# A change to a kernel

A Trainium2 kernel in raw Bass. Each change is traced through the code before it is run; then its result is given, and at the end why.

## The inputs

From the reference program:

~~~python
kernel_name = 'mk_macaron_d1_jaxref_r8_d0baf5'
~~~

The reference program's inputs, by name, type and shape:

~~~text
L0_attn_x: float32 [4, 1024, 128]
L0_attn_w_q12: float32 [128, 256]
L0_attn_w_k12: float32 [128, 256]
L0_attn_w_v: float32 [128, 128]
L0_attn_lambda_q1: float32 [128]
L0_attn_lambda_k1: float32 [128]
L0_attn_lambda_q2: float32 [128]
L0_attn_lambda_k2: float32 [128]
L0_ffn_Wr: float32 [8, 128]
L0_ffn_br: float32 [8]
L0_ffn_W1: float32 [8, 512, 128]
L0_ffn_b1: float32 [8, 512]
L0_ffn_W2: float32 [8, 128, 512]
L0_ffn_b2: float32 [8, 128]
L0_ffn_gamma: float32 [128]
L0_ffn_beta: float32 [128]
~~~

## The kernel

This version passes the check below. Parts that the changes do not touch are left out, as marked.

~~~python
import concourse.bass as bass
from concourse import mybir
from contextlib import ExitStack
F32 = mybir.dt.float32
F32R = mybir.dt.float32r
I32 = mybir.dt.int32
ALU = mybir.AluOpType
ACT = mybir.ActivationFunctionType
AX_X = mybir.AxisListType.X
PE, DVE = mybir.EngineType.PE, mybir.EngineType.DVE
P = 128
class Steps:
# ... lines 13 to 16 left out
    def then(self, ins):
        ins.then_inc(self.sem, 1)
        self.n += 1
        self.eng.wait_ge(self.sem, self.start + self.n)
def macaron_kernel(nc, x_in, w_q12, w_k12, w_v, lq1, lk1, lq2, lk2, Wr, br, W1, b1, W2, b2, gamma, beta, out):
    BATCHES, S, D = x_in.shape
    E, F, _ = W1.shape
    TB = S // P
    NT = BATCHES * TB
    N = BATCHES * S
    FC = F // P
    PAIRS = 2 * TB
# ... lines 29 to 34 left out
    SCALE = float(D) ** -0.25
# ... lines 36 to 43 left out
    with ctx:
        def sb(name, cols, dt=F32, parts=P):
            return ctx.enter_context(nc.sbuf_tensor(name, [parts, cols], dt))
# ... lines 47 to 52 left out
        tgt = sb("tgt", NT * D)
# ... lines 54 to 58 left out
        brb = sb("brb", E)
        brt = sb("brt", E * TB)
        wrT = sb("wrT", E)
        wr = tgt[0:E, 0:D]
        b1r = tgt[0:E * FC, 6 * D:7 * D]
        qkw, wv = sb("qkw", 4 * D), sb("wv", D)
        ident, ones, upper = sb("ident", P), sb("ones", P), sb("upper", P)
# ... lines 66 to 72 stand in the diff
        G = E * TB
        lg, eq, oh1, oh2, cnt, pos, run = (sb(n, G) for n in ("lg", "eq", "oh1", "oh2", "cnt", "pos", "run"))
        first, segm = sb("first", G), sb("segm", G)
        m1, m2, kk, ex, den = (sb(n, TB) for n in ("m1", "m2", "kk", "ex", "den"))
        wts = sb("wts", NT * 2)
        slotf, slot = sb("slotf", 2 * TB), sb("slot", 2 * 2 * TB, I32)
        carry, base = sb("carry", E), sb("base", E)
        carry_i = sb("carry_i", E, I32)
# ... lines 81 to 83 left out
        weights_at = sb("weights_at", SLOTS, I32, parts=1)
        biases_at = sb("biases_at", SLOTS, I32, parts=1)
        row_of = sb("row_of", SLOTS, I32, parts=1)
        padrows = sb("padrows", ROW)
        xh, xl = sb("xh", 2 * P, F32R), sb("xl", 2 * P, F32R)
        zb = sb("zb", PAIRS * D)
        xn = sb("xn", TB * D)
# ... lines 91 to 103 left out
        eidf, offf, roff = (lent(SLOTS)[0:1, :] for _ in range(3))
        raw1, raw2 = scratch[:, 0:E * F], scratch[:, E * F:2 * E * F]
        mx, nb = sb("mx", 2 * TB), sb("nb", 2 * TB)
        l1, l2 = sb("l1", TB), sb("l2", TB)
        r1, r2, cc = sb("r1", TB), sb("r2", TB), sb("cc", TB)
# ... lines 109 to 122 stand in the diff
            "xl_ready", "h_ps", "h_sb", "hT_ps", "hT_sb", "y_ps", "y_sb", "z_used", "xn_ready",
            "xnT_ps", "xnT_sb", "proj_ps", "proj_act", "proj_dve", "v_ps", "v_sb",
            "s_ps", "nb_ready", "p_ready", "diff_ready", "dT_ps", "dT_sb", "oT_ps", "oT_sb", "o_ps",
            "values_added", "beta_added", "ss_ready", "so_ready", "x_done", "stored"))
        x_loaded = [sem(f"x_loaded{b}") for b in range(BATCHES)]
        xt_loaded = [sem(f"xt_loaded{r}") for r in range(RING)]
        rows_sent = [sem(f"rows_sent{par}") for par in range(2)]
        went_by = sem("went_by")
        z_loaded = [sem(f"z_loaded{h}") for h in range(2)]
        y_sent = [sem(f"y_sent{r}") for r in range(RING)]
        def cols(t, i, n):
            return t[:, i * n:(i + 1) * n] if isinstance(i, int) else t[:, bass.ds(i * n, n)]
        x_v = x_in.rearrange("b (p j) d -> b p (j d)", p=P)
        out_v = out.rearrange("b (p j) d -> b p (j d)", p=P)
# ... lines 137 to 143 stand in the diff
        xt_v = xt.rearrange("p (r c) -> p r c", r=RING)
        def by_expert(t):
            return t[:, :].rearrange("p (e t) -> p e t", e=E)
        def by_tile(t):
            return t[:, :].rearrange("p (e t) -> p t e", e=E)
        def over_experts(t):
            return t[:, :].unsqueeze(2).broadcast_to([P, TB, E])
        def over_tiles(t):
            return t[:, :].unsqueeze(2).broadcast_to([P, E, TB])
        def expert_offsets(eng, table, step, at, s, n):
            _, values = nc.values_load_multi_w_load_instructions(
# ... lines 155 to 161 stand in the diff
                eng.wait_ge(sem, v)
            eng.sem_inc(went_by, 1)
        block = ctx.enter_context(nc.Block())
        @block.sync
        def _(sp):
            for b in range(BATCHES):
                sp.dma_start(x[:, b * TB * D:(b + 1) * TB * D], x_v[b]).then_inc(x_loaded[b], 16)
            sp.dma_start(raw2.rearrange("d (e f) -> d e f", e=E), W2.rearrange("e d f -> d e f")).then_inc(w_loaded, 16)
            def experts(p):
                if p == 0:
                    sp.wait_ge(masks_made, 1)
# ... lines 173 to 178 left out
                for par in range(2):
                    sp.wait_ge(rows_sent[par], 16 * PAIRS * BATCHES // 2 * (p + 1))
# ... lines 181 to 214 left out
        def _(pool):
            steps = Steps(pool, pool_step)
# ... lines 217 to 219 left out
            pool.memset(nhalf[:, :], -0.5)
# ... lines 221 to 223 left out
            pool.iota(dest[:, :], [[2 * S, BATCHES], [2, TB], [1, 2]], base=0, channel_multiplier=2 * TB)
            pool.iota(base[:, :], [[REGION, E]], base=0, channel_multiplier=0, allow_small_or_imprecise_dtypes=True)
            pool.iota(first[:, :], [[-1, E], [0, TB]], base=E, channel_multiplier=0, allow_small_or_imprecise_dtypes=True)
            pool.iota(tile128[:, :], [[P, NT]], base=0, channel_multiplier=0, allow_small_or_imprecise_dtypes=True)
            steps.then(pool.iota(sidx[:, :], [[1, SLOTS]], base=0, channel_multiplier=0, allow_small_or_imprecise_dtypes=True))
            pool.affine_select(out=ident[:, :], in_=ident[:, :], compare_op=ALU.not_equal, fill=1.0, base=0,
                               pattern=[[-1, P]], channel_multiplier=1)
            pool.affine_select(out=upper[:, :], in_=upper[:, :], compare_op=ALU.is_gt, fill=0.0, base=0,
                               pattern=[[1, P]], channel_multiplier=-1)
            pool.iota(padrows[:, D:ROW].bitcast(I32), [[0, 1]], base=2 * N, channel_multiplier=1)
            steps.then(pool.affine_select(out=by_expert(segm), in_=by_expert(segm), compare_op=ALU.not_equal, fill=0.0, base=0,
                                          pattern=[[0, E], [1, TB]], channel_multiplier=0))
            pool.nop().then_inc(masks_made, 1)
# ... lines 237 to 243 stand in the diff
                    xb = x[:, b * TB * D:(b + 1) * TB * D].rearrange("p (j d) -> p j d", j=TB)
                    pool.tensor_tensor(xb, xb, betab[:, :].unsqueeze(1).broadcast_to([P, TB, D]), ALU.add).then_inc(beta_added, 1)
            def scatter(p, b, par, tiles=range(TB)):
                if tiles[0] == 0:
                    wait_apart(pool, (slots_ready, BATCHES * p + b + 1), (rows_copied, BATCHES * p + b + 1))
                for j in tiles:
                    for k in range(2):
                        pool.indirect_dma_start(rows, bass.IndirectOffsetOnAxis(slot_v[:, par, j, k:k + 1], 0),
                                                rowbuf_v[:, par, j, k, :], None).then_inc(rows_sent[par], 16)
            def experts(p):
                def send(lap, r):
                    wait_apart(pool, (y_sb, SLOTS * p + lap * RING + r + 1))
                    pool.indirect_dma_start(results, bass.IndirectOffsetOnAxis(xt_v[:, r, D:ROW].bitcast(I32), 0),
# ... lines 257 to 261 left out
            def value_scale(b, g):
                pool.wait_ge(ss_ready, GROUPS * b + g + 1)
                part = slice(g * QG, (g + 1) * QG)
                steps.then(pool.tensor_scalar(so[:, part], ss[:, part], OUT_GAIN / D, OUT_GAIN * EPS, ALU.mult, ALU.add))
                steps.then(pool.tensor_tensor(so[:, part], so[:, part], nhalf[:, 0:QG], ALU.pow))
                pool.tensor_tensor(so[:, part], so[:, part], r1[:, part], ALU.mult).then_inc(so_ready, 1)
# ... lines 268 to 296 left out
            scatter(1, BATCHES - 2, 0, range(TB // 2, TB))
            scatter(1, BATCHES - 1, 1)
            add_beta(1)
            experts(1)
            for b in range(BATCHES):
# ... lines 302 to 309 stand in the diff
            for i, l in enumerate((lq1, lk1, lq2, lk2)):
                act.dma_start(lamv[:, i:i + 1], l.rearrange("(d a) -> d a", a=1)).then_inc(small_loaded, 16)
# ... lines 312 to 318 stand in the diff
                    act.wait_ge(wT_ps, 2 * g + 1)
# ... lines 320 to 325 stand in the diff
                act.activation(rowbuf_v[:, par, :, 1, 0:D], rb, ACT.Copy)
                act.activation(cols(tgt, b, TB * D).rearrange("p (j d) -> p j d", j=TB), rb, ACT.Copy).then_inc(rows_copied, 1)
            def copy_tgtT(a, i):
                act.wait_ge(tgtT_ps, 2 * a + i + 1)
                act.activation(tgtT[:, i * 512:(i + 1) * 512], bank(7), ACT.Copy).then_inc(tgtT_sb, 1)
# ... lines 331 to 364 left out
            def copy_v(b, i):
                act.wait_ge(v_ps, 2 * b + i + 1)
                act.activation(v[:, i * 512:(i + 1) * 512], bank(7), ACT.Copy).then_inc(v_sb, 1)
# ... lines 368 to 376 left out
            def squares(b, g):
                act.wait_ge(o_ps, GROUPS * b + g + 1)
                for q in range(QG):
                    i = g * QG + q
# ... lines 381 to 387 stand in the diff
                        act.wait_ge(nb_ready, 2 * t + m + 1)
                        if m == 0 and t >= 3:
                            act.wait_ge(dT_ps, t - 2)
                        if m == 1 and t >= 2:
                            act.wait_ge(diff_ready, t - 1)
                        act.activation(pp, banks[:, 2 * m * 512:(2 * m + 2) * 512], ACT.Exp,
                                       bias=nb[:, 2 * i + m:2 * i + m + 1], scale=SCALE,
                                       accum_out=ll[:, i:i + 1]).then_inc(p_ready, 1)
                last, after = b > 0, b < BATCHES - 1
                a = BATCHES + b - 1
                for i in range(TB):
                    probabilities(i)
                    if last and i == 0:
                        dT_copy(b - 1, TB - 1)
                    if last and i == 2:
                        o_copy(b - 1, 1)
                    if last and i == 3:
                        squares(b - 1, 1)
                    if i >= 2:
# ... lines 407 to 419 stand in the diff
                    copy_proj(b + 1)
# ... lines 421 to 446 stand in the diff
            def three(o, ah, al, bh, bl):
# ... lines 448 to 456 stand in the diff
                pe.wait_ge(w_loaded, 32)
                for g in experts:
                    if g >= 2:
                        pe.wait_ge(w1_sb, g - 1)
                        pe.wait_ge(w2_sb, g - 1)
# ... lines 462 to 464 left out
                    ins.then_inc(wT_ps, 1)
                    for c in range(FC):
                        k = g * FC + c
                        ins = pe.transpose(bank(2 + g % 2, c * P, (c + 1) * P), raw2[:, k * P:(k + 1) * P], ident[:, :])
                    ins.then_inc(wT_ps, 1)
            def turn_rows(a, par, i):
# ... lines 471 to 476 stand in the diff
            def logits(a):
                pe.wait_ge(tgtT_sb, 2 * a + 2)
                lo = bank(7, 0, G).rearrange("p (e t) -> p e t", e=E)
                for j in range(TB):
                    ins = pe.matmul(lo[:, :, j], tgtT[:, j * P:(j + 1) * P], wrT[:, :], start=True, stop=True)
                ins.then_inc(logits_ps, 1)
# ... lines 483 to 486 left out
            def route(a, par):
                for i in range(2):
                    turn_rows(a, par, i)
                logits(a)
                prefix(a)
# ... lines 492 to 548 left out
            def turn_xn(b):
                pe.wait_ge(xn_ready, b + 1)
                if b:
                    pe.wait_ge(dT_sb, TB * b - 2)
                for t in range(TB):
                    ins = pe.transpose(bank(4 + t // 4, (t % 4) * P, (t % 4 + 1) * P), xn[:, t * D:(t + 1) * D], ident[:, :])
                ins.then_inc(xnT_ps, 1)
            def project(b):
                pe.wait_ge(xnT_sb, b + 1)
                for m in range(8):
# ... lines 559 to 561 left out
                    elif b:
                        pe.wait_ge(p_ready, 2 * TB * b - 1 + m // 2)
                    pe.matmul(bank(m % 4), qkw[:, (m // 2) * D:(m // 2 + 1) * D], xnT[:, h], start=True, stop=True).then_inc(proj_ps, 1)
            def project_v(b, i):
                if i:
                    pe.wait_ge(v_sb, 2 * b + 1)
# ... lines 568 to 587 left out
            def values(b, g, half):
                if half == 0:
                    pe.wait_ge(dT_sb, TB * b + (g + 1) * QG)
                    pe.wait_ge(v_sb, 2 * b + 2)
# ... lines 592 to 603 left out
            def attention(b):
                last, after = b > 0, b < BATCHES - 1
                a = BATCHES + b - 1
                pe.wait_ge(proj_act, 4 * b + 4)
                pe.wait_ge(proj_dve, 4 * b + 4)
                for i in range(TB):
                    scores(b, i)
                    if last and i == 0:
                        turn(b - 1, TB - 1)
                    if last and i in (1, 2):
                        values(b - 1, 1, i - 1)
                    if last and i == 3:
                        turn_back(b - 1, 1)
                        if b > 1:
                            pe.wait_ge(slots_ready, a)
                    if i >= 2:
                        turn(b, i - 2)
                    if i in (3, 4):
# ... lines 622 to 646 stand in the diff
                    weights(range((b - 1) * E // 2, b * E // 2))
            pe.wait_ge(lam_in, 1)
            pe.matmul(bank(5, 0, 2), ones[:, :], lamp[:, :], start=True, stop=True).then_inc(lam_ps, 1)
            pe.wait_ge(w1_sb, E)
            pe.wait_ge(w2_sb, E)
# ... lines 652 to 654 left out
            turn_xn(0)
            project(0)
            for b in range(BATCHES):
                attention(b)
            turn(BATCHES - 1, TB - 1)
# ... lines 660 to 678 stand in the diff
                dve.tensor_tensor(lamp[:, 1:2], lamv[:, 2:3], lamv[:, 3:4], ALU.mult).then_inc(lam_in, 1)
            def weights(experts):
                for g in experts:
                    dve.wait_ge(w_half, g + 1)
                    dve.tensor_tensor(w1l[:, g * F:(g + 1) * F], bank(g % 2), w1h[:, g * F:(g + 1) * F].bitcast(F32),
                                      ALU.subtract).then_inc(w1_sb, 1)
            def minus_lambda():
                dve.wait_ge(lam_exp, 1)
                steps.then(dve.tensor_tensor(nlam[:, :], lame[:, 1:2], lame[:, 0:1], ALU.subtract))
                steps.then(dve.tensor_scalar(nlam[:, :], nlam[:, :], -LAMBDA_INIT, None, ALU.add))
            def linked(ins):
                ins.then_inc(dve_step, 1)
                steps.n += 1
                wait_apart(dve, (dve_step, steps.start + steps.n))
            def tile_stats(st, src, tiles=range(TB)):
                for j in tiles:
                    ins = dve.bn_stats(st[:, j * 6:(j + 1) * 6], src(j))
                return ins
            def batch_stats(st, n):
# ... lines 698 to 708 stand in the diff
                return xn[:, j * D:(j + 1) * D]
            def x_stats(b, n):
                if n:
# ... lines 712 to 723 stand in the diff
            def choose(a):
                dve.wait_ge(lg_read, a + 1)
                for m, oh in ((m1, oh1), (m2, oh2)):
                    steps.then(dve.tensor_reduce(m[:, :], by_tile(lg), AX_X, ALU.max))
                    steps.then(dve.tensor_tensor(by_tile(eq), by_tile(lg), over_experts(m), ALU.is_equal))
                    steps.then(dve.tensor_tensor(eq[:, :], eq[:, :], first[:, :], ALU.mult))
                    steps.then(dve.tensor_reduce(kk[:, :], by_tile(eq), AX_X, ALU.max))
                    steps.then(dve.tensor_tensor(by_tile(oh), by_tile(eq), over_experts(kk), ALU.is_equal))
                    if oh is oh1:
                        steps.then(dve.scalar_tensor_tensor(lg[:, :], oh1[:, :], -3.0e38, lg[:, :], ALU.mult, ALU.add))
# ... lines 734 to 740 stand in the diff
                steps.then(dve.reciprocal(den[:, :], den[:, :]))
                dve.tensor_copy(w[:, :, 0], den[:, :])
                dve.tensor_tensor(w[:, :, 1], ex[:, :], den[:, :], ALU.mult)
                dve.wait_ge(prefix_ps, a + 1)
                steps.then(dve.tensor_tensor_scan(run[:, :], segm[:, :], bank(7, G, 2 * G), 0.0, ALU.mult, ALU.add))
                steps.then(dve.tensor_tensor(pos[:, :], run[:, :], bank(7, G, 2 * G), ALU.subtract))
                steps.then(dve.tensor_tensor(pos[:, :], pos[:, :], bank(7, 0, G), ALU.add))
                steps.then(dve.tensor_tensor(by_expert(pos), by_expert(pos), over_tiles(carry), ALU.add))
                steps.then(dve.tensor_tensor(carry[:, :], carry[:, :], by_expert(run)[:, :, TB - 1], ALU.add))
                sv = slotf[:, :].rearrange("p (t k) -> p t k", k=2)
                for k, oh in enumerate((oh1, oh2)):
# ... lines 752 to 759 stand in the diff
            def table():
                dve.tensor_copy(carry_i[:, :], carry[:, :])
                steps.then(dve.tensor_tensor(carry[:, :], carry[:, :], base[:, :], ALU.subtract))
                c1 = cmp1[:, :].rearrange("p (e t) -> p e t", e=E)
                steps.then(dve.tensor_tensor(c1, carry[0:1, :].unsqueeze(2).broadcast_to([1, E, NT]),
                                             tile128[:, :].unsqueeze(1).broadcast_to([1, E, NT]), ALU.is_gt))
                steps.then(dve.tensor_reduce(ntile[:, :], c1, AX_X, ALU.add))
                steps.then(dve.tensor_tensor_scan(tend[:, :], onesE[:, :], ntile[:, :], 0.0, ALU.mult, ALU.add))
# ... lines 768 to 770 left out
                steps.then(dve.tensor_reduce(eidf[:, :], c2, AX_X, ALU.add))
                steps.then(dve.tensor_tensor(c2, c2, ntile[:, :].unsqueeze(1).broadcast_to([1, SLOTS, E]), ALU.mult))
                steps.then(dve.tensor_reduce(offf[:, :], c2, AX_X, ALU.add))
                steps.then(dve.tensor_tensor(offf[:, :], sidx[:, :], offf[:, :], ALU.subtract))
                steps.then(dve.tensor_scalar(offf[:, :], offf[:, :], float(P), None, ALU.mult))
                steps.then(dve.scalar_tensor_tensor(roff[:, :], eidf[:, :], float(REGION), offf[:, :], ALU.mult, ALU.add))
                dve.tensor_scalar(row_of[:, :], roff[:, :], float(E * REGION), None, ALU.min)
                dve.tensor_scalar(weights_at[:, :], eidf[:, :], float(E - 1), float(F), ALU.min, ALU.mult)
                steps.then(dve.tensor_scalar(biases_at[:, :], eidf[:, :], float(E - 1), float(BIAS), ALU.min, ALU.mult))
                dve.tensor_copy(carry[:, :], base[:, :]).then_inc(table_ready, 1)
            def experts(p):
                def later(s, n):
                    return p > 0 or not isinstance(s, int) or s >= n
                def x_rest(s, u):
                    g, k = SLOTS * p + s, u % 2
                    dve.wait_ge(xh_ready, g + 1)
                    dve.tensor_tensor(xl[:, k * P:(k + 1) * P], bank(k, 0, P), xh[:, k * P:(k + 1) * P].bitcast(F32),
                                      ALU.subtract).then_inc(xl_ready, 1)
                def relu(s, u):
# ... lines 790 to 793 left out
                    for c in range(FC):
                        ins = dve.tensor_scalar(hT[:, k * F + c * P:k * F + (c + 1) * P], bank(4 + k, c * P, (c + 1) * P),
                                                biases[:, c:][:, bass.ds(b_at[u], 1)], 0.0, ALU.add, ALU.max)
                    ins.then_inc(hT_sb, 1)
                def add_b2(s, u):
# ... lines 799 to 803 left out
                    dve.tensor_tensor(ys[:, r * D:(r + 1) * D], bank(6 + k, 0, D), biases[:, FC:][:, bass.ds(b_at[u], D)], ALU.add).then_inc(y_sb, 1)
# ... lines 805 to 825 left out
            def merge_tiles(p, b, tiles):
                h = tiles[0] * 2 // TB
                dve.wait_ge(z_loaded[h], 16 * (BATCHES * p + b + 1))
                def w(j, k):
                    c = (b * TB + j) * 2 + k
                    return wts[:, c:c + 1]
                for j in tiles:
                    c = (b * TB + j) * D
                    ins = dve.scalar_tensor_tensor(xn_tile(j), zb[:, 2 * j * D:(2 * j + 1) * D], w(j, 0), tgt[:, c:c + D], ALU.mult, ALU.add)
                steps.then(ins)
                for j in tiles:
                    ins = dve.scalar_tensor_tensor(xn_tile(j), zb[:, (2 * j + 1) * D:(2 * j + 2) * D], w(j, 1), xn_tile(j), ALU.mult, ALU.add)
                if (tiles[-1] + 1) * 2 % TB == 0:
                    ins.then_inc(z_used, 1)
                    dve.wait_ge(z_used, 2 * (BATCHES * p + b) + h + 1)
                else:
                    steps.then(ins)
                return tile_stats(st_r, xn_tile, tiles)
            def merge_center(n):
                dve.wait_ge(ln_stats, n + 1)
                for j in range(TB):
                    ins = dve.scalar_tensor_tensor(xn_tile(j), xn_tile(j), mv[n % 2][:, j, 0:1], gammab[:, :], ALU.subtract, ALU.mult)
                steps.then(ins)
            def merge_add(p, b, n):
                dve.wait_ge(ln_rstd, n + 1)
                dve.wait_ge(beta_added, BATCHES * p + b + 1)
                for j in range(TB):
                    xj = x_tile(b)(j)
                    ins = dve.scalar_tensor_tensor(xj, xn_tile(j), rs[n % 2][:, j:j + 1], xj, ALU.mult, ALU.add)
                if p:
                    ins.then_inc(x_done, 1)
                    dve.wait_ge(x_done, b + 1)
                else:
                    steps.then(ins)
            def merge(p, b, n):
                for h in range(2):
                    ins = merge_tiles(p, b, range(h * TB // 2, (h + 1) * TB // 2))
                linked(ins)
# ... lines 864 to 871 stand in the diff
                    dve.tensor_copy(qk[:, m * 512:(m + 1) * 512], bank(m % 4)).then_inc(proj_dve, 1)
            def add_values(b, g):
                dve.wait_ge(so_ready, GROUPS * b + g + 1)
                for q in range(QG):
                    i = g * QG + q
                    xi = x_tile(b)(i)
                    ins = dve.scalar_tensor_tensor(xi, bank(6, q * P, (q + 1) * P), so[:, i:i + 1], xi, ALU.mult, ALU.add)
                ins.then_inc(values_added, 1)
                dve.wait_ge(values_added, GROUPS * b + g + 1)
            def attention(b, n):
                def maxima(i):
                    for m in range(2):
# ... lines 884 to 886 left out
                        dve.tensor_scalar(nb[:, c], mx[:, c], -SCALE, None, ALU.mult).then_inc(nb_ready, 1)
                def difference(i):
# ... lines 889 to 892 left out
                    steps.then(dve.tensor_scalar(cc[:, c], l1[:, c], r2[:, c], nlam[:, 0:1], ALU.mult, ALU.mult))
                    pp = p1[(TB * b + i) % 3]
                    dve.scalar_tensor_tensor(pp, p2[i % 2], cc[:, c], pp, ALU.mult, ALU.add).then_inc(diff_ready, 1)
                last, after = b > 0, b < BATCHES - 1
                a = BATCHES + b - 1
                for i in range(TB):
# ... lines 899 to 925 stand in the diff
                    choose(a)
                if after:
                    copy_proj(b + 1, (1, 3))
                difference(TB - 1)
                if after:
                    copy_proj(b + 1, (5, 7))
                add_values(b, 0)
                if last:
                    place(a, b - 1)
                return n
# ... lines 936 to 944 stand in the diff
                if 0 < b < 3:
                    weights(range((b - 1) * E // 2, b * E // 2))
            minus_lambda()
            table()
            experts(0)
# ... lines 950 to 963 stand in the diff
                merge(1, b, n + 1 + b)
_INS = ['L0_attn_x', 'L0_attn_w_q12', 'L0_attn_w_k12', 'L0_attn_w_v', 'L0_attn_lambda_q1', 'L0_attn_lambda_k1',
        'L0_attn_lambda_q2', 'L0_attn_lambda_k2', 'L0_ffn_Wr', 'L0_ffn_br', 'L0_ffn_W1', 'L0_ffn_b1', 'L0_ffn_W2',
        'L0_ffn_b2', 'L0_ffn_gamma', 'L0_ffn_beta']
# ... lines 968 to 985 left out
~~~

## The check

Each version is built for the chip and then run in the instruction-level simulator with its race detector on. The run must end, and the outputs must be finite and agree with the reference within bounds. A version can fail by a data race, a semaphore race, a deadlock, NaN or inf, wrong values, a read of memory that it has not written, or a refusal by the build. The simulator fills memory that was never written with NaN and refuses most reads of bytes that still belong to an earlier tile. The race detector takes semaphore waits and drains, with what follows from them, as order. Queue order serves between TensorE's matmuls and transposes, except in the row-tile case below; on another engine it does not order a compute instruction's write after an earlier compute instruction's read, whatever the distance. It also counts as data races, when nothing orders them, two engines on one PSUM bank and 32-partition quadrant, reads included; two matmuls from different row tiles of one tiling mode into one bank and quadrant; and two Pool instructions in which different Q7 cores both read or both write the same 16 partitions, the cores being counted from each operand's start partition. A wait on an engine's compute instruction covers its earlier compute instructions. Most reads of SBUF or PSUM bytes last written under another tensor's name are refused, padding included.

## Change 1, to the kernel above

~~~diff
--- before.py
+++ after.py
@@ -66,7 +66,7 @@
         lamv, lamp, lame, nlam = sb("lamv", 4), sb("lamp", 2), sb("lame", 2), sb("nlam", 1)
         nhalf = sb("nhalf", TB)
         st_x, st_r = sb("st_x", TB * 6), sb("st_r", TB * 6)
-        mv2, rs2 = sb("mv", 2 * TB * 2), sb("rs", 2 * TB)
+        mv2, rs2, nm2 = sb("mv", 2 * TB * 2), sb("rs", 2 * TB), sb("nm", 2 * TB)
         rowbuf = sb("rowbuf", 2 * TB * 2 * ROW)
         dest = sb("dest", NT * 2, I32)
         tgtT = sb("tgtT", TB * P)
@@ -109,14 +109,14 @@
         oT = sb("oT", QG * P)
         sq = oT
         ss, so = sb("ss", TB), sb("so", TB)
-        (w_loaded, small_loaded, masks_made, pool_step, dve_step, wT_ps, w_half, w1_sb, w2_sb, wr_ps,
+        (router_loaded, router_ready, w_loaded, small_loaded, masks_made, pool_step, dve_step, wT_ps, w_half, w1_sb, w2_sb, wr_ps,
          lam_in, lam_ps, lam_exp, ln_stats, ln_rstd, rows_ready, rows_copied, tgtT_ps, tgtT_sb, logits_ps, lg_read,
          gap_ready, gap_exp, cnt_ready, prefix_ps, slots_ready, table_ready, pads_sent,
          xT_ps, xh_ready, xl_ready, h_ps, h_sb, hT_ps, hT_sb, y_ps, y_sb,
          z_used, xn_ready, xnT_ps, xnT_sb, proj_ps, proj_act, proj_dve,
          v_ps, v_sb, s_ps, nb_ready, p_ready, diff_ready, dT_ps, dT_sb, oT_ps, oT_sb, o_ps, values_added, beta_added,
          ss_ready, so_ready, x_done, stored) = (sem(n) for n in (
-            "w_loaded", "small_loaded", "masks_made", "pool_step", "dve_step", "wT_ps", "w_half",
+            "router_loaded", "router_ready", "w_loaded", "small_loaded", "masks_made", "pool_step", "dve_step", "wT_ps", "w_half",
             "w1_sb", "w2_sb", "wr_ps", "lam_in", "lam_ps", "lam_exp", "ln_stats", "ln_rstd", "rows_ready",
             "rows_copied", "tgtT_ps", "tgtT_sb", "logits_ps", "lg_read", "gap_ready", "gap_exp", "cnt_ready",
             "prefix_ps", "slots_ready", "table_ready", "pads_sent", "xT_ps", "xh_ready",
@@ -137,7 +137,7 @@
         results_v = results.rearrange("(b p j) d -> b p (j d)", p=P, b=BATCHES)
         rowbuf_v = rowbuf[:, :].rearrange("p (a j k r) -> p a j k r", a=2, j=TB, k=2)
         mv = [mv2[:, i * 2 * TB:(i + 1) * 2 * TB].rearrange("p (j c) -> p j c", c=2) for i in range(2)]
-        rs = [rs2[:, i * TB:(i + 1) * TB] for i in range(2)]
+        rs, nm = ([t[:, i * TB:(i + 1) * TB] for i in range(2)] for t in (rs2, nm2))
         bias_v = biases[:, :].rearrange("p (e c) -> p e c", e=E)
         dest_v = dest[:, :].rearrange("p (t k) -> p t k", k=2)
         slot_v = slot[:, :].rearrange("p (a j k) -> p a j k", a=2, k=2)
@@ -155,7 +155,7 @@
                 table[0:1, s:s + n] if isinstance(s, int) else table[0:1, bass.ds(s, n)], engines=[eng], min_val=0, max_val=(E - 1) * step,
                 skip_runtime_bounds_check_because="VectorE clamps the table to the last expert")
             return {at + i: value for i, value in enumerate(values)}
-        N_SMALL = 13
+        N_SMALL = 10
         GROUPS = TB // QG
         def wait_apart(eng, *waits):
             for sem, v in waits:
@@ -237,7 +237,9 @@
             def rstd(n):
                 wait_apart(pool, (ln_stats, n + 1))
                 steps.then(pool.tensor_scalar(rs[n % 2], mv[n % 2][:, :, 1], EPS, 0.0, ALU.add, ALU.add))
-                pool.tensor_tensor(rs[n % 2], rs[n % 2], nhalf[:, :], ALU.pow).then_inc(ln_rstd, 1)
+                steps.then(pool.tensor_tensor(rs[n % 2], rs[n % 2], nhalf[:, :], ALU.pow))
+                steps.then(pool.tensor_tensor(nm[n % 2], mv[n % 2][:, :, 0], rs[n % 2], ALU.mult))
+                pool.tensor_scalar(nm[n % 2], nm[n % 2], -1.0, 0.0, ALU.mult, ALU.add).then_inc(ln_rstd, 1)
             def add_beta(p):
                 pool.wait_ge(rows_ready, BATCHES * (p + 1))
                 for b in range(BATCHES):
@@ -302,8 +304,9 @@
                 rstd(4 * BATCHES + b)
         @block.scalar
         def _(act):
-            act.dma_start(wr[:, :], Wr).then_inc(small_loaded, 16)
-            act.dma_start(brb[:, :], br.partition_broadcast(P)).then_inc(small_loaded, 16)
+            act.dma_start(wr[:, :], Wr).then_inc(router_loaded, 16)
+            act.dma_start(b1r, b1.rearrange("e (c f) -> (e c) f", f=P)).then_inc(router_loaded, 16)
+            act.dma_start(brb[:, :], br.partition_broadcast(P)).then_inc(router_loaded, 16)
             act.dma_start(qkw[:, 0:2 * D], w_q12).then_inc(small_loaded, 16)
             act.dma_start(qkw[:, 2 * D:4 * D], w_k12).then_inc(small_loaded, 16)
             act.dma_start(wv[:, :], w_v).then_inc(small_loaded, 16)
@@ -312,7 +315,6 @@
             act.dma_start(gammab[:, :], gamma.partition_broadcast(P)).then_inc(small_loaded, 16)
             act.dma_start(betab[:, :], beta.partition_broadcast(P)).then_inc(small_loaded, 16)
             act.dma_start(bias_v[:, :, FC:BIAS], b2.partition_broadcast(P)).then_inc(small_loaded, 16)
-            act.dma_start(b1r, b1.rearrange("e (c f) -> (e c) f", f=P)).then_inc(small_loaded, 16)
             act.dma_start(raw1.rearrange("f (g d) -> f g d", d=D), W1.rearrange("e (c f) d -> f (e c) d", f=P)).then_inc(w_loaded, 16)
             def weights(experts):
                 for g in experts:
@@ -320,6 +322,19 @@
                     act.activation(w1h[:, g * F:(g + 1) * F], bank(g % 2), ACT.Copy).then_inc(w_half, 1)
                     act.wait_ge(wT_ps, 2 * g + 2)
                     act.activation(w2T[:, g * F:(g + 1) * F], bank(2 + g % 2), ACT.Copy).then_inc(w2_sb, 1)
+            def normalise(dst, b, n):
+                act.wait_ge(ln_rstd, n + 1)
+                for j in range(TB):
+                    c = (b * TB + j) * D
+                    ins = act.activation(dst(j), x[:, c:c + D], ACT.Identity, scale=rs[n % 2][:, j:j + 1], bias=nm[n % 2][:, j:j + 1])
+                return ins
+            def make_rows(p, b, n):
+                par, sent = b % 2, BATCHES // 2 * p + b // 2
+                if sent:
+                    act.wait_ge(rows_sent[par], 16 * PAIRS * sent)
+                normalise(lambda j: rowbuf_v[:, par, j, 0, 0:D], b, n).then_inc(rows_ready, 1)
+            def make_xn(b, n):
+                normalise(lambda j: xn[:, j * D:(j + 1) * D], b, n).then_inc(xn_ready, 1)
             def copy_rows(p, b, par):
                 act.wait_ge(rows_ready, BATCHES * p + b + 1)
                 rb = rowbuf_v[:, par, :, 0, 0:D]
@@ -381,7 +396,7 @@
                     ins = act.activation(sq[:, q * D:(q + 1) * D], bank(6, q * P, (q + 1) * P), ACT.Square,
                                          scale=r1[:, i:i + 1], accum_out=ss[:, i:i + 1])
                 ins.then_inc(ss_ready, 1)
-            def attention(b):
+            def attention(b, n):
                 def probabilities(i):
                     t = TB * b + i
                     for m, (pp, ll) in enumerate(((p1[t % 3], l1), (p2[t % 2], l2))):
@@ -407,13 +422,17 @@
                         dT_copy(b, i - 2)
                     if i in (3, 4):
                         copy_v(b, i - 3)
+                    if last and i == 5:
+                        make_rows(1, b - 1, n + after)
+                    if after and i == 6:
+                        make_xn(b + 1, n + after + last)
+                    if last and i == 6:
+                        copy_tgtT(a, 0)
+                if last:
+                    copy_tgtT(a, 1)
                 o_copy(b, 0)
-                if last:
-                    copy_tgtT(a, 0)
                 if after:
                     copy_xnT(b + 1)
-                if last:
-                    copy_tgtT(a, 1)
                 squares(b, 0)
                 dT_copy(b, TB - 2)
                 if after:
@@ -421,26 +440,32 @@
                 if last:
                     gap(a)
                     copy_rows(1, b - 1, (b - 1) % 2)
-            def route(p, b, par):
+                return n + 2 * after + last
+            def route(p, b, par, n):
+                make_rows(p, b, n)
                 copy_rows(p, b, par)
                 for i in range(2):
                     copy_tgtT(BATCHES * p + b, i)
                 gap(BATCHES * p + b)
-            for b in range(BATCHES):
-                route(0, b, b % 2)
+            act.wait_ge(wr_ps, 1)
+            for b in range(BATCHES):
+                route(0, b, b % 2, b)
                 if 0 < b < 3:
                     weights(range((b - 1) * E // 2, b * E // 2))
             act.wait_ge(lam_ps, 1)
             act.activation(lame[:, :], bank(5, 0, 2), ACT.Exp).then_inc(lam_exp, 1)
             experts(0)
+            n = BATCHES + 1
+            make_xn(0, n)
             copy_xnT(0)
             copy_proj(0)
-            for b in range(BATCHES):
-                attention(b)
+            n += 1
+            for b in range(BATCHES):
+                n = attention(b, n)
             dT_copy(BATCHES - 1, TB - 1)
             o_copy(BATCHES - 1, 1)
             squares(BATCHES - 1, 1)
-            route(1, BATCHES - 1, 1)
+            route(1, BATCHES - 1, 1, n)
             experts(1)
         @block.tensor
         def _(pe):
@@ -448,9 +473,9 @@
                 pe.matmul(o, ah, bh, start=True, stop=False)
                 pe.matmul(o, ah, bl, start=False, stop=False)
                 return pe.matmul(o, al, bh, start=False, stop=True)
-            def small_weights():
+            def router_weights():
                 pe.wait_ge(masks_made, 1)
-                pe.wait_ge(small_loaded, 16 * N_SMALL)
+                pe.wait_ge(router_loaded, 48)
                 pe.transpose(bank(4, 0, E), wr[:, :], ident[0:E, 0:E])
                 pe.transpose(bank(4, E, E + E * FC), b1r, ident[0:E * FC, 0:E * FC]).then_inc(wr_ps, 1)
             def weights(experts):
@@ -471,6 +496,8 @@
                 pe.wait_ge(rows_ready, a + 1)
                 if i:
                     pe.wait_ge(tgtT_sb, 2 * a + 1)
+                elif a:
+                    pe.wait_ge(slots_ready, a)
                 for j in range(4):
                     ins = pe.transpose(bank(7, j * P, (j + 1) * P), rowbuf_v[:, par, 4 * i + j, 0, 0:D], ident[:, :])
                 ins.then_inc(tgtT_ps, 1)
@@ -622,25 +649,24 @@
                         project_v(b, i - 3)
                     if i in (6, 7):
                         values(b, 0, i - 6)
+                    if last and i in (6, 7):
+                        pe.wait_ge(v_sb, 2 * b + 2)
+                        turn_rows(a, (b - 1) % 2, i - 6)
                 if last:
-                    pe.wait_ge(v_sb, 2 * b + 2)
-                    turn_rows(a, (b - 1) % 2, 0)
+                    logits(a)
                 if after:
                     turn_xn(b + 1)
-                if last:
-                    turn_rows(a, (b - 1) % 2, 1)
                 turn_back(b, 0)
                 if after:
                     pe.wait_ge(xnT_sb, b + 2)
                 turn(b, TB - 2)
-                if last:
-                    logits(a)
                 if after:
                     project(b + 1)
                 if last:
                     pe.wait_ge(lg_read, a + 1)
                     prefix(a)
-            small_weights()
+            router_weights()
+            pe.wait_ge(router_ready, 1)
             for b in range(BATCHES):
                 route(b, b % 2)
                 if 0 < b < 3:
@@ -660,19 +686,21 @@
             for half in range(2):
                 values(BATCHES - 1, 1, half)
             turn_back(BATCHES - 1, 1)
-            pe.wait_ge(slots_ready, 2 * BATCHES - 1)
             route(2 * BATCHES - 1, 1)
             pe.wait_ge(table_ready, 2)
             experts(1)
         @block.vector
         def _(dve):
             steps = Steps(dve, dve_step)
-            def small_weights():
+            def router_weights():
                 dve.wait_ge(wr_ps, 1)
                 dve.tensor_copy(wrT[:, :], bank(4, 0, E))
                 dve.tensor_copy(bias_v[:, :, 0:FC], bank(4, E, E + E * FC).rearrange("p (e c) -> p e c", e=E))
                 dve.tensor_copy(by_expert(brt), over_tiles(brb))
-                dve.tensor_copy(carry[:, :], base[:, :])
+                dve.tensor_copy(carry[:, :], base[:, :]).then_inc(router_ready, 1)
+                dve.wait_ge(router_ready, 1)
+            def small_weights():
+                dve.wait_ge(small_loaded, 16 * N_SMALL)
                 dve.tensor_scalar(gammab[:, :], gammab[:, :], 0.5, None, ALU.mult)
                 dve.tensor_scalar(betab[:, :], betab[:, :], 0.5, None, ALU.mult)
                 dve.tensor_tensor(lamp[:, 0:1], lamv[:, 0:1], lamv[:, 1:2], ALU.mult)
@@ -698,11 +726,6 @@
                 for j in range(TB):
                     ins = dve.bn_aggr(mv[n % 2][:, j, :], st[:, j * 6:(j + 1) * 6])
                 ins.then_inc(ln_stats, 1)
-            def normalise(dst, src, n):
-                dve.wait_ge(ln_rstd, n + 1)
-                for j in range(TB):
-                    ins = dve.tensor_scalar(dst(j), src(j), mv[n % 2][:, j, 0:1], rs[n % 2][:, j:j + 1], ALU.subtract, ALU.mult)
-                return ins
             def x_tile(b):
                 return lambda j: x[:, (b * TB + j) * D:(b * TB + j + 1) * D]
             def xn_tile(j):
@@ -712,12 +735,6 @@
                     dve.wait_ge(ln_stats, n)
                 linked(tile_stats(st_x, x_tile(b)))
                 batch_stats(st_x, n)
-            def make_rows(p, b, n):
-                par, sent = b % 2, BATCHES // 2 * p + b // 2
-                if sent:
-                    dve.wait_ge(rows_sent[par], 16 * PAIRS * sent)
-                normalise(lambda j: rowbuf_v[:, par, j, 0, 0:D], x_tile(b), n)
-                dve.tensor_copy(rowbuf_v[:, par, :, :, D].bitcast(I32), dest_v[:, b * TB:(b + 1) * TB, :]).then_inc(rows_ready, 1)
             def read_logits(a):
                 dve.wait_ge(logits_ps, a + 1)
                 dve.tensor_tensor(lg[:, :], bank(7, 0, G), brt[:, :], ALU.add).then_inc(lg_read, 1)
@@ -734,7 +751,10 @@
                 dve.tensor_tensor(cnt[:, :], oh1[:, :], oh2[:, :], ALU.add).then_inc(cnt_ready, 1)
                 dve.tensor_tensor(ex[:, :], m2[:, :], m1[:, :], ALU.subtract).then_inc(gap_ready, 1)
             def place(a, b):
-                par = b % 2
+                par, sent = b % 2, a // 2
+                if sent:
+                    dve.wait_ge(rows_sent[par], 16 * PAIRS * sent)
+                dve.tensor_copy(rowbuf_v[:, par, :, :, D].bitcast(I32), dest_v[:, b * TB:(b + 1) * TB, :])
                 dve.wait_ge(gap_exp, a + 1)
                 steps.then(dve.tensor_scalar(den[:, :], ex[:, :], 1.0, None, ALU.add))
                 w = wts[:, b * 2 * TB:(b + 1) * 2 * TB].rearrange("p (t k) -> p t k", k=2)
@@ -752,8 +772,7 @@
                     steps.then(dve.tensor_tensor(eq[:, :], oh[:, :], pos[:, :], ALU.mult))
                     steps.then(dve.tensor_reduce(sv[:, :, k], by_tile(eq), AX_X, ALU.add))
                 dve.tensor_copy(slot[:, par * 2 * TB:(par + 1) * 2 * TB], slotf[:, :]).then_inc(slots_ready, 1)
-            def route(p, b, n):
-                make_rows(p, b, n)
+            def route(p, b):
                 read_logits(BATCHES * p + b)
                 choose(BATCHES * p + b)
                 place(BATCHES * p + b, b)
@@ -864,8 +883,6 @@
                 batch_stats(st_r, n)
                 merge_center(n)
                 merge_add(p, b, n)
-            def make_xn(b, n):
-                normalise(xn_tile, x_tile(b), n).then_inc(xn_ready, 1)
             def copy_proj(b, ms):
                 for m in ms:
                     dve.wait_ge(proj_ps, 8 * b + m + 1)
@@ -899,27 +916,22 @@
                     maxima(i)
                     if i:
                         difference(i - 1)
-                    if after and i in (0, 1):
-                        merge_tiles(0, b + 1, range(2 * i, 2 * i + 2))
+                    if after and i == 0:
+                        merge_tiles(0, b + 1, range(TB // 2))
+                    if after and i == 1:
+                        linked(merge_tiles(0, b + 1, range(TB // 2, TB)))
+                        batch_stats(st_r, n)
                     if after and i == 2:
-                        linked(merge_tiles(0, b + 1, range(4, TB)))
-                        batch_stats(st_r, n)
+                        merge_center(n)
                     if after and i == 3:
-                        merge_center(n)
+                        merge_add(0, b + 1, n)
+                        n += 1
                     if last and i == 4:
                         add_values(b - 1, 1)
-                    if after and i == 4:
-                        merge_add(0, b + 1, n)
+                        x_stats(b - 1, n)
                         n += 1
-                    if last and i == 5:
-                        x_stats(b - 1, n)
                     if after and i == 5:
-                        x_stats(b + 1, n + last)
-                    if last and i == 6:
-                        make_rows(1, b - 1, n)
-                        n += 1
-                    if after and i == 6:
-                        make_xn(b + 1, n)
+                        x_stats(b + 1, n)
                         n += 1
                 if last:
                     read_logits(a)
@@ -936,9 +948,11 @@
             for b in range(2):
                 dve.wait_ge(x_loaded[b], 16)
                 x_stats(b, b)
-            small_weights()
-            for b in range(BATCHES):
-                route(0, b, b)
+            router_weights()
+            for b in range(BATCHES):
+                route(0, b)
+                if b == 0:
+                    small_weights()
                 if b < 2:
                     dve.wait_ge(x_loaded[b + 2], 16)
                     x_stats(b + 2, b + 2)
@@ -950,14 +964,13 @@
             n = BATCHES
             merge(0, 0, n)
             x_stats(0, n + 1)
-            make_xn(0, n + 1)
             copy_proj(0, (1, 3, 5, 7))
             n += 2
             for b in range(BATCHES):
                 n = attention(b, n)
             add_values(BATCHES - 1, 1)
             x_stats(BATCHES - 1, n)
-            route(1, BATCHES - 1, n)
+            route(1, BATCHES - 1)
             table()
             experts(1)
             for b in range(BATCHES):
~~~

### Trace

1. Hunks in order.
- `nm2`, 2*TB fp32 columns (64 B per partition), viewed as `nm`.
- Semaphores `router_loaded` and `router_ready`; `N_SMALL` 13 to 10.
- Pool `rstd` also makes `nm = -mean*rstd`.
- ACT DMAs: wr, b1r and brb count on `router_loaded`.
- `normalise`, `make_rows`, `make_xn` move from DVE to ACT (rowbuf, xn, x, rs, nm).
- ACT attention and route: new order, counter `n`, wait on `wr_ps`.
- PE: `router_weights`, `router_ready`, a `slots_ready` wait in `turn_rows`, bank 7 work moved into iterations 6 and 7.
- DVE: `small_weights` split and delayed; the dest copy moves to `place`; merge and statistics come earlier.

2. Load counts. Still on `small_loaded`: qkw 2, wv 1, lamv 4, gammab, betab, b2, which is 10, matching `16 * N_SMALL`. On `router_loaded`: 3, matching 48. PE no longer waits for qkw and wv itself. It waits `lam_in`, which DVE raises after its wait for 160, and the projections come later. The b2 DMA writes columns FC onward, while the router copy writes 0:FC. Closed.

3. Does ACT overwrite wr or b1r inside `tgt`? `copy_rows(0,0)` writes columns 0 to 8D. ACT first does `act.wait_ge(wr_ps, 1)`, raised by the transpose that follows the wr one, so both reads are over. DVE's brb read follows the same `wr_ps`, which PE issued after 48. wrT and bank 4: `pe.wait_ge(router_ready, 1)` precedes the routes. brt and carry have DVE's own wait. Pool's base, first and dest reach DVE through masks_made and wr_ps. Closed.

4. Could `betab` be halved too late for Pool? `add_beta(0)` waits rows_ready 4, now ACT's. That needs ln_rstd 4, hence ln_stats 4 from `x_stats(3, 3)`, which DVE issues after `small_weights`. The wait on the DVE instruction covers the halving. ACT's own x reads precede rows_ready 4 as well, so Pool may write x. For p=1 the wait is 8, again after every ACT row read.

5. Statistic numbers. DVE: merge(0,0) is 4, x_stats(0) is 5, attention starts at 6. ACT: `n = BATCHES + 1` gives 5, then 6.
- b=0: merge 6, x_stats(1) 7; ACT make_xn uses n+1 = 7.
- b=1: merge 8, x_stats(0) 9, x_stats(2) 10; ACT uses 9 and 10.
- b=2: 11, 12, 13; ACT 12 and 13.
- b=3: x_stats(2) 14; ACT n+0 = 14.
The final route uses 15 on both, and the last merges 16 to 19 match `rstd(4 * BATCHES + b)`.

6. Can Pool overwrite rs/nm[n%2], or DVE overwrite mv, while ACT or Pool still uses n-2? The DVE reader used to give this order.
- n=2: x_stats(2) follows route(0,0), whose `read_logits` waits PE's logits, which wait ACT's tgtT copies, issued after make_rows(0). n=3 is alike.
- n=4 and 5: slots 2 and 3 closed by routes 2 and 3.
- n=6: 4 was DVE's merge_add. n=7: 5 was make_xn(0), before the projections that feed `maxima`.
- n=9: 7, make_xn(1), precedes projection 1. n=10: 8 is DVE's.
- n=11: 9, make_rows(1,0), precedes read_logits(4). n=12: 10, make_xn(2). n=13: 11, DVE's.
- n=14: 12, rows behind read_logits(5). n=15: 13. n=16: 14. n=17: 15.
ACT's ln_rstd wait covers Pool's mv mean read, since the increment is on the last nm instruction and the nm product is closed by `steps.then`. No gap.

7. rowbuf. ACT waits `rows_sent[par]` at 256*sent. Phase 0 b=2 gives sent 1; phase 1 b=0 gives 2; b=3 gives 3. That total needs every scatter of the parity, each issued after rows_copied and slots_ready, so ACT's, PE's and the DMAs' reads are over. The next scatter on the parity needs later rows_copied and slots_ready values, so no foreign increment meets the wait. `place` uses `a // 2`: a=2 gives 1, a=7 gives 3, equal to ACT's figures. Its dest column is written before slots_ready, for which scatter waits. PE transposes read only 0:D. Closed.

8. xn. merge_tiles(b+1) writes tiles 0-3 at i=0 after `maxima(0)`, hence after PE's scores and so after turn_xn(b). ACT's make_xn(b+1) overwrites merged data that merge_add read at i=3; it waits ln_rstd of x_stats(b+1), issued at i=5. merge_add ends with `steps.then`, so x is final when measured. The z halves: tiles 0-3 give h=0 and 8%8=0, tiles 4-7 give h=1 and 16%8=0; for b=0 z_used reaches 3 then 4, as waited. st_r was last aggregated before an x_stats that waits ln_stats; st_x likewise waits on `ln_stats, n`.

9. Bank 7. In phase 0 turn_rows(a,0) now waits slots_ready a, so DVE's prefix reads by place(a-1) are over; a=0 has no earlier reader. In attention the last V copies are at i=4 and PE waits v_sb 2b+2 before the transposes at i=6. At i=7 it waits tgtT_sb 2a+1. `logits` waits 2a+2, after ACT's second copy. a=7 waits slots_ready 7, equal to the removed line. The accumulation between the two value halves: its output lines are left out. In the old order, too, the first turn_rows wrote bank 7 before turn_back with only a v_sb wait and its own rows_ready wait, and that form is race-free, so the values cannot be in bank 7; a transpose there clears only bank 7's bits, as the Trainium skill's PSUM page gives the zero region.

10. Deadlock, b=1. PE i=6 needs rows_ready 5 from ACT i=5, which needs DVE x_stats(0) at i=4. That needs add_values(0,1), hence squares by ACT at i=3 and turn_back at PE i=3. None looks forward. ACT i=6 make_xn needs DVE i=5 x_stats(2), which needs maxima(5) and difference(4), both fed earlier. PE i=7 needs copy_tgtT(4,0), at ACT i=6. ACT i=7 dT_copy(5) needs turn(5), which PE issues before turn_rows at i=7. After the loop: tgtT copy 1, logits, turn_xn, o_copy, turn_back, copy_xnT, squares; each waits only on earlier work.
Pool's middle order is left out. DVE issues merge statistics, x_stats(b-1), x_stats(b+1) as before. merge_add at i=3 now precedes add_values at i=4. If Pool serves value_scale(b-1,1) first, that needs ACT's i=3 squares, whose maxima(3) precedes merge_add. Either Pool order runs.

11. oT doubles as sq, and ACT's o_copy(b,0) moved later. squares(b-1,1) at i=3 leads through ss_ready, so_ready and add_values to later nb_ready waits on ACT, so the two writes stay ordered. squares(b,0) waits o_ps, behind PE's read of oT.

12. Operands. ACT Identity takes `[128,1]` scale and bias, as the Trainium skill's ScalarE page states, with one fused rounding. Pool's new operands are all SBUF fp32. x*r - mean*r differs from (x-mean)*r by rounding only; a top-2 near tie could flip, which is unlikely.

13. Forecast: nothing found is certain or likely to fail. The riskiest access is Pool's rewrite of rs/nm while ACT may still read slot n-2; it is closed in phase 0 by `dve.wait_ge(logits_ps, a + 1)` and in attention by the score and logits chain. Residual risk lies in the omitted Pool order and in rounding at the router. A pass is expected.

Verdict before the run: it passes the check (chance of passing: 84 in 100).

### Result

The version passed the check.

## Why change 1 passed

A near version failed with a data race:

~~~text
RaceCondition: Single-core race (core 0)
WRITE(tgt) without proper synchronization with prior op WRITE(tgt) that updates small_loaded to 16, but this WRITE only waited on small_loaded >= 0. The prior op is SDMA packets on HWDGE queue of Activation (qActDynamicHW) engines 0,1,2,3,4,5,6,7 (#0 on engine 0).
Prior Instruction I-1837 : ACT DMACopy out=[dt.float32@tgt_set:[[4096, 8], [1, 128]]] in=[dt.float32@in_L0_ffn_Wr_dram_set:[[128, 8], [1, 128]]] queue=qActDynamicHW mode=Copy oob_is_err=True cce_op=AluOpType.bypass single_packet=False ant_dge_precooked=True  update:S[small_loaded]+=16
[cut]
~~~

From that version to this one (the hunks that bear on the fault; 6 others are left out):

~~~diff
--- before.py
+++ after.py
@@ -305,6 +305,7 @@
         @block.scalar
         def _(act):
-            act.dma_start(wr[:, :], Wr).then_inc(small_loaded, 16)
-            act.dma_start(brb[:, :], br.partition_broadcast(P)).then_inc(small_loaded, 16)
+            act.dma_start(wr[:, :], Wr).then_inc(router_loaded, 16)
+            act.dma_start(b1r, b1.rearrange("e (c f) -> (e c) f", f=P)).then_inc(router_loaded, 16)
+            act.dma_start(brb[:, :], br.partition_broadcast(P)).then_inc(router_loaded, 16)
             act.dma_start(qkw[:, 0:2 * D], w_q12).then_inc(small_loaded, 16)
             act.dma_start(qkw[:, 2 * D:4 * D], w_k12).then_inc(small_loaded, 16)
@@ -448,4 +448,5 @@
                     copy_tgtT(BATCHES * p + b, i)
                 gap(BATCHES * p + b)
+            act.wait_ge(wr_ps, 1)
             for b in range(BATCHES):
                 route(0, b, b % 2, b)
@@ -473,7 +474,7 @@
                 pe.matmul(o, ah, bl, start=False, stop=False)
                 return pe.matmul(o, al, bh, start=False, stop=True)
-            def small_weights():
+            def router_weights():
                 pe.wait_ge(masks_made, 1)
-                pe.wait_ge(small_loaded, 16 * N_SMALL)
+                pe.wait_ge(router_loaded, 48)
                 pe.transpose(bank(4, 0, E), wr[:, :], ident[0:E, 0:E])
                 pe.transpose(bank(4, E, E + E * FC), b1r, ident[0:E * FC, 0:E * FC]).then_inc(wr_ps, 1)
@@ -496,4 +497,6 @@
                 if i:
                     pe.wait_ge(tgtT_sb, 2 * a + 1)
+                elif a:
+                    pe.wait_ge(slots_ready, a)
                 for j in range(4):
                     ins = pe.transpose(bank(7, j * P, (j + 1) * P), rowbuf_v[:, par, 4 * i + j, 0, 0:D], ident[:, :])
@@ -663,5 +666,6 @@
                     pe.wait_ge(lg_read, a + 1)
                     prefix(a)
-            small_weights()
+            router_weights()
+            pe.wait_ge(router_ready, 1)
             for b in range(BATCHES):
                 route(b, b % 2)
@@ -690,10 +693,13 @@
         def _(dve):
             steps = Steps(dve, dve_step)
-            def small_weights():
+            def router_weights():
                 dve.wait_ge(wr_ps, 1)
                 dve.tensor_copy(wrT[:, :], bank(4, 0, E))
                 dve.tensor_copy(bias_v[:, :, 0:FC], bank(4, E, E + E * FC).rearrange("p (e c) -> p e c", e=E))
                 dve.tensor_copy(by_expert(brt), over_tiles(brb))
-                dve.tensor_copy(carry[:, :], base[:, :])
+                dve.tensor_copy(carry[:, :], base[:, :]).then_inc(router_ready, 1)
+                dve.wait_ge(router_ready, 1)
+            def small_weights():
+                dve.wait_ge(small_loaded, 16 * N_SMALL)
                 dve.tensor_scalar(gammab[:, :], gammab[:, :], 0.5, None, ALU.mult)
                 dve.tensor_scalar(betab[:, :], betab[:, :], 0.5, None, ALU.mult)
~~~

The easiest place to break was `tgt`, which holds `wr = tgt[0:E, 0:D]` and `b1r` until PE has transposed them. `copy_rows` on ACT writes `tgt` from its first column. Once ACT makes the rows itself, nothing it waits for (`ln_rstd`, then its own `rows_ready`) follows the weight loads. In the unchanged kernel DVE's `make_rows` came after `small_weights()`, whose `dve.wait_ge(wr_ps, 1)` follows PE's wait on the loads, so `rows_ready` carried that order.

The near version moved the work to ACT without a substitute. Its message names a write of `tgt` against the `Wr` DMA write of `tgt`, with the writer having "only waited on small_loaded >= 0". The second instruction is cut off; it is likely the Copy in `copy_rows`. The passing version adds `act.wait_ge(wr_ps, 1)` before the first route. `wr_ps` is raised by the second transpose, after `pe.wait_ge(router_loaded, 48)`, so both loads have landed and both reads are over. The rule comes from the check and the message: a wait must order the two writes. The Trainium skill's DMA page agrees that only the full increment means the data landed.

The same diff adds `pe.wait_ge(slots_ready, a)` for bank 7, which DVE's row-making had covered; no run shows that line's removal alone.

On a chip. No chip run of this version is shown, and a pass in the simulator leaves that open.

The trace in hindsight. The forecast was right. Step 3 decided it: it asked whether ACT overwrites `wr` or `b1r` and closed it with `act.wait_ge(wr_ps, 1)`. Recounted: 3 loads give 48, 10 give 160; `rows_sent` steps of 256; 16 to 19 for the last merges. Step 9's claim about the value halves rested on left-out lines and argued partly from the older order; step 10's Pool order was left out too, and step 12 guessed that rounding flips no top-2 choice. The pass settles the first two doubts for the simulator and these inputs only; on the third it shows only that the outputs stayed within bounds.

To carry over. When work moves from one engine to another, list the waits that the old engine had already passed, and check that the new one has an equivalent before it first writes a buffer that also stages loaded weights.
